# First raw-engine version of a four-layer pre-norm GNN: edge prep, node tables, windowed scatter by one-hot matmul, hand-built semaphores

A Trainium2 kernel in raw Bass, reviewed for correctness before it was run.

## The reference

~~~python
import numpy as np
import jax
import jax.numpy as jnp
def _softmax(x, axis=-1):
    return jax.nn.softmax(x, axis=axis)
def _gelu(x):
    return jax.nn.gelu(x, approximate=True)
def _silu(x):
    return jax.nn.silu(x)
def _sigmoid(x):
    return jax.nn.sigmoid(x)
def _layernorm(x, axis=-1, eps=1e-05):
    m = jnp.mean(x, axis=axis, keepdims=True)
    v = jnp.var(x, axis=axis, keepdims=True)
    return (x - m) / jnp.sqrt(v + eps)
def _scatter_add(tgt, idx, src, axis=0):
    return tgt.at[idx].add(src)
def _segment_sum(src, seg, n):
    return jax.ops.segment_sum(src, seg, n)
kernel_name = 'mk_gnn_preln_d4_gnn_r16_0a44e4'
def setup_inputs(seed: int=0):
    np.random.seed(seed)
    _w = jnp.asarray
    def _rec_inputs():
        import jax
        import jax.numpy as jnp
        _gk = jax.random.key(seed)
        x = -0.000202 + 1 * jax.random.normal(jax.random.fold_in(_gk, 1), (6250, 128), jnp.float32)
        src = jax.random.randint(jax.random.fold_in(_gk, 2), (200000,), 0, 6250, jnp.int32)
        dst = jnp.minimum((6250 * jax.random.uniform(jax.random.fold_in(_gk, 3), (200000,)) ** 2.0).astype(jnp.int32), 99999)
        _o = jnp.argsort(dst, stable=True)
        src = src[_o]
        dst = dst[_o]
        edge_type_8 = jax.random.randint(jax.random.fold_in(_gk, 13), (200000,), 0, 8, jnp.int32)
        edge_weight1 = jax.random.uniform(jax.random.fold_in(_gk, 14), (200000, 1), jnp.float32, 0.0, 0.999999)
        return (x, src, dst, edge_type_8, edge_weight1)
    x, src, dst, edge_type_8, edge_weight1 = _rec_inputs()
    def _L0_gnn_setup():
        import jax, jax.numpy as jnp
        import numpy as np
        N_NODES = 3125
        IN_CH = 128
        OUT_CH = 128
        N_EDGES = 40000
        key = jax.random.key(seed)
        k1, k2, k3, k4 = jax.random.split(key, 4)
        x = jax.random.normal(k1, (N_NODES, IN_CH), dtype=jnp.float32)
        edge_index = jax.random.randint(k2, (2, N_EDGES), 0, N_NODES, dtype=jnp.int64)
        bound = 1.0 / np.sqrt(2 * IN_CH)
        W = jax.random.uniform(k3, (OUT_CH, 2 * IN_CH), minval=-bound, maxval=bound, dtype=jnp.float32)
        b = jax.random.uniform(k4, (OUT_CH,), minval=-bound, maxval=bound, dtype=jnp.float32)
        return {'x': x, 'edge_index': edge_index, 'W': W, 'b': b}
    _L0_gnn_all = _L0_gnn_setup()
    _L0_gnn_in = {k: v for k, v in _L0_gnn_all.items() if k in ('W', 'b')}
    del _L0_gnn_all
    def _L1_gnn_setup():
        import jax, jax.numpy as jnp
        import numpy as np
        N_NODES = 3125
        N_EDGES = 50000
        IN_FEAT = 128
        OUT_FEAT = 128
        key = jax.random.key(seed)
        ks = jax.random.split(key, 9)
        s = 1.0 / np.sqrt(IN_FEAT)
        return {'x': jax.random.normal(ks[0], (N_NODES, IN_FEAT), dtype=jnp.float32), 'src': jax.random.randint(ks[1], (N_EDGES,), 0, N_NODES), 'dst': jax.random.randint(ks[2], (N_EDGES,), 0, N_NODES), 'W1': jax.random.uniform(ks[3], (IN_FEAT, OUT_FEAT), jnp.float32, -s, s), 'b1': jax.random.uniform(ks[4], (OUT_FEAT,), jnp.float32, -s, s), 'W2': jax.random.uniform(ks[5], (OUT_FEAT, 1), jnp.float32, -s, s), 'b2': jax.random.uniform(ks[6], (1,), jnp.float32, -s, s), 'W4': jax.random.uniform(ks[7], (IN_FEAT, OUT_FEAT), jnp.float32, -s, s), 'b4': jax.random.uniform(ks[8], (OUT_FEAT,), jnp.float32, -s, s)}
    _L1_gnn_all = _L1_gnn_setup()
    _L1_gnn_in = {k: v for k, v in _L1_gnn_all.items() if k in ('W1', 'b1', 'W2', 'b2', 'W4', 'b4')}
    del _L1_gnn_all
    def _L2_gnn_setup():
        import jax, jax.numpy as jnp
        import numpy as np
        N = 3125
        E = 50000
        D = 128
        EPS = 1e-12
        key = jax.random.key(seed)
        ks = jax.random.split(key, 8)
        x = jax.random.normal(ks[0], (N, D), dtype=jnp.float32)
        edge_index = jax.random.randint(ks[1], (2, E), 0, N, dtype=jnp.int64)
        s = 1.0 / np.sqrt(D)
        Wp = jax.random.uniform(ks[2], (D, D), jnp.float32, -s, s)
        bp = jax.random.uniform(ks[3], (D,), jnp.float32, -s, s)
        Wl = jax.random.uniform(ks[4], (D, D), jnp.float32, -s, s)
        bl = jax.random.uniform(ks[5], (D,), jnp.float32, -s, s)
        Wr = jax.random.uniform(ks[6], (D, D), jnp.float32, -s, s)
        return {'x': x, 'edge_index': edge_index, 'Wp': Wp, 'bp': bp, 'Wl': Wl, 'bl': bl, 'Wr': Wr}
    _L2_gnn_all = _L2_gnn_setup()
    _L2_gnn_in = {k: v for k, v in _L2_gnn_all.items() if k in ('Wp', 'bp', 'Wl', 'bl', 'Wr')}
    del _L2_gnn_all
    def _L3_gnn_setup():
        import jax, jax.numpy as jnp
        import numpy as np
        N_NODES = 625
        N_EDGES = 40000
        IN_FEAT = 128
        OUT_FEAT = 128
        NUM_RELS = 8
        key = jax.random.key(seed)
        ks = jax.random.split(key, 7)
        feat = jax.random.normal(ks[0], (N_NODES, IN_FEAT), dtype=jnp.float32)
        weight = jax.random.normal(ks[1], (NUM_RELS, IN_FEAT, OUT_FEAT), dtype=jnp.float32) * 0.05
        loop_weight = jax.random.normal(ks[2], (IN_FEAT, OUT_FEAT), dtype=jnp.float32) * 0.05
        norm = jax.random.uniform(ks[3], (N_EDGES, 1), dtype=jnp.float32)
        src = jax.random.randint(ks[4], (N_EDGES,), 0, N_NODES, dtype=jnp.int32)
        dst = jax.random.randint(ks[5], (N_EDGES,), 0, N_NODES, dtype=jnp.int32)
        etypes = jax.random.randint(ks[6], (N_EDGES,), 0, NUM_RELS, dtype=jnp.int32)
        return {'feat': feat, 'weight': weight, 'loop_weight': loop_weight, 'norm': norm, 'src': src, 'dst': dst, 'etypes': etypes}
    _L3_gnn_all = _L3_gnn_setup()
    _L3_gnn_in = {k: v for k, v in _L3_gnn_all.items() if k in ('weight', 'loop_weight')}
    del _L3_gnn_all
    return {'x': x, 'src': src, 'dst': dst, 'edge_type_8': edge_type_8, 'edge_weight1': edge_weight1, 'L0_gnn_W': _L0_gnn_in['W'], 'L0_gnn_b': _L0_gnn_in['b'], 'L1_gnn_W1': _L1_gnn_in['W1'], 'L1_gnn_b1': _L1_gnn_in['b1'], 'L1_gnn_W2': _L1_gnn_in['W2'], 'L1_gnn_b2': _L1_gnn_in['b2'], 'L1_gnn_W4': _L1_gnn_in['W4'], 'L1_gnn_b4': _L1_gnn_in['b4'], 'L2_gnn_Wp': _L2_gnn_in['Wp'], 'L2_gnn_bp': _L2_gnn_in['bp'], 'L2_gnn_Wl': _L2_gnn_in['Wl'], 'L2_gnn_bl': _L2_gnn_in['bl'], 'L2_gnn_Wr': _L2_gnn_in['Wr'], 'L3_gnn_weight': _L3_gnn_in['weight'], 'L3_gnn_loop_weight': _L3_gnn_in['loop_weight']}
def reference(x, src, dst, edge_type_8, edge_weight1, L0_gnn_W, L0_gnn_b, L1_gnn_W1, L1_gnn_b1, L1_gnn_W2, L1_gnn_b2, L1_gnn_W4, L1_gnn_b4, L2_gnn_Wp, L2_gnn_bp, L2_gnn_Wl, L2_gnn_bl, L2_gnn_Wr, L3_gnn_weight, L3_gnn_loop_weight):
    import jax
    import jax.numpy as jnp
    def _L0_gnn_ref(x, edge_index, W, b):
        import jax, jax.numpy as jnp
        import numpy as np
        N_NODES = 3125
        IN_CH = 128
        OUT_CH = 128
        N_EDGES = 40000
        src, dst = (edge_index[0], edge_index[1])
        neighbor_sum = jax.ops.segment_sum(x[src], dst, num_segments=x.shape[0])
        neighbor_count = jax.ops.segment_sum(jnp.ones((src.shape[0],), dtype=x.dtype), dst, num_segments=x.shape[0])
        neighbor_mean = neighbor_sum / jnp.clip(neighbor_count, 1.0)[:, None]
        h = jnp.concatenate([x, neighbor_mean], axis=-1)
        return h @ W.T + b
    def _L1_gnn_ref(x, src, dst, W1, b1, W2, b2, W4, b4):
        import jax, jax.numpy as jnp
        import numpy as np
        N_NODES = 3125
        N_EDGES = 50000
        IN_FEAT = 128
        OUT_FEAT = 128
        n_nodes = x.shape[0]
        theta = x[dst] - x[src]
        w = jax.nn.sigmoid(jax.nn.relu(theta @ W1 + b1) @ W2 + b2)
        w_theta = w * theta
        agg = jax.ops.segment_sum(w_theta, dst, num_segments=n_nodes)
        indeg = jax.ops.segment_sum(jnp.ones((dst.shape[0], 1), x.dtype), dst, num_segments=n_nodes)
        return agg + indeg * (x @ W4 + b4)
    def _L2_gnn_ref(x, edge_index, Wp, bp, Wl, bl, Wr):
        import jax, jax.numpy as jnp
        import numpy as np
        N = 3125
        E = 50000
        D = 128
        EPS = 1e-12
        src, dst = (edge_index[0], edge_index[1])
        n = x.shape[0]
        h = jax.nn.relu(x @ Wp.T + bp)
        msg = h[src]
        agg = jax.ops.segment_sum(msg, dst, num_segments=n)
        cnt = jax.ops.segment_sum(jnp.ones((msg.shape[0],), x.dtype), dst, num_segments=n)
        mean = agg / jnp.maximum(cnt, 1.0)[:, None]
        out = mean @ Wl.T + bl + x @ Wr.T
        out = jax.nn.elu(out)
        norm = jnp.sqrt(jnp.sum(out * out, axis=-1, keepdims=True))
        out = out / jnp.maximum(norm, EPS)
        return x + out
    def _L3_gnn_ref(feat, weight, loop_weight, norm, src, dst, etypes):
        import jax, jax.numpy as jnp
        import numpy as np
        N_NODES = 625
        N_EDGES = 40000
        IN_FEAT = 128
        OUT_FEAT = 128
        NUM_RELS = 8
        all_h = jnp.einsum('ni,rio->rno', feat, weight)
        msg = all_h[etypes, src] * norm
        h = jax.ops.segment_sum(msg, dst, num_segments=feat.shape[0])
        h = h + feat @ loop_weight
        return h
    edge_index = jnp.stack([src, dst])
    h = jnp.maximum(_layernorm(x, axis=-1), 0.0)
    x = x + _L0_gnn_ref(h, edge_index, L0_gnn_W, L0_gnn_b)
    h = jnp.maximum(_layernorm(x, axis=-1), 0.0)
    x = x + _L1_gnn_ref(h, src, dst, L1_gnn_W1, L1_gnn_b1, L1_gnn_W2, L1_gnn_b2, L1_gnn_W4, L1_gnn_b4)
    h = jnp.maximum(_layernorm(x, axis=-1), 0.0)
    x = x + _L2_gnn_ref(h, edge_index, L2_gnn_Wp, L2_gnn_bp, L2_gnn_Wl, L2_gnn_bl, L2_gnn_Wr)
    h = jnp.maximum(_layernorm(x, axis=-1), 0.0)
    x = x + _L3_gnn_ref(h, L3_gnn_weight, L3_gnn_loop_weight, edge_weight1, src, dst, edge_type_8)
    return x
_drawn_inputs = setup_inputs
def setup_inputs(seed=0):
    import zlib
    import numpy as np
    out = dict(_drawn_inputs(seed))
    spreads = {}
    factors = {'L1_gnn_b1': 27.253,
     'L2_gnn_Wp': 64.0,
     'L2_gnn_bp': 64.0,
     'L2_gnn_Wl': 64.0,
     'L2_gnn_bl': 64.0,
     'L2_gnn_Wr': 64.0,
     'L3_gnn_loop_weight': 4.156}
    for name, (base, spread) in spreads.items():
        noise = np.random.default_rng([zlib.crc32(name.encode()), seed]).standard_normal(out[name].shape)
        drawn = base * np.exp(spread * noise) if base else spread * noise
        out[name] = jnp.asarray(drawn.astype(out[name].dtype))
    for name, factor in factors.items():
        out[name] = (out[name] * factor).astype(out[name].dtype)
    return out
~~~

## The kernel

A first version; none has passed the check yet.

The kernel runs all four graph layers on one core with node features resident in SBUF. Each layer normalises the nodes, writes a per-node table to DRAM, gathers table rows per edge tile, and sums them with one-hot matmuls into a 64-node window that is added into a transposed accumulator. Because the edges are sorted by `dst`, four tiles of 128 edges share one window whose start is read at run time. Five instruction queues are built in one sequential pass, and every wait takes the counter value returned when its producer was appended.

~~~python
import concourse.bass as bass
from concourse import mybir
from concourse.alu_op_type import AluOpType as ALU
from contextlib import ExitStack
ACT = mybir.ActivationFunctionType
AXX = mybir.AxisListType.X
F32, I32, U32 = mybir.dt.float32, mybir.dt.int32, mybir.dt.uint32
P = 128
TPG = 4
WIN = 64
CH = 4
NSLOT = 7
EPS_LN, EPS_NORM = 1e-5, 1e-12
class Sem:
    def __init__(self, handle):
        self.handle, self.value = handle, 0
class Queue:
    def __init__(self):
        self.items = []
    def do(self, make, sem=None, by=1):
        if sem is None:
            self.items.append(lambda eng: make(eng))
            return None
        sem.value += by
        self.items.append(lambda eng: make(eng).then_inc(sem.handle, by))
        return sem.value
    def dma(self, make, sem):
        return self.do(make, sem, 16)
    def wait(self, sem, value):
        if value:
            self.items.append(lambda eng: eng.wait_ge(sem.handle, value))
    def emit(self, eng):
        for item in self.items:
            item(eng)
def gnn_program(nc, ins, out):
    x_in = ins["x"]
    n_nodes, d = x_in.shape
    n_edges = ins["src"].shape[0]
    n_rel = ins["L3_gnn_weight"].shape[0]
    assert d == P
    nb = -(-n_nodes // P)
    npad = nb * P
    nt = -(-n_edges // P)
    ng = -(-nt // TPG)
    nr = -(-nt // P)
    chunks = [(c, min(CH, nb - c)) for c in range(0, nb, CH)]
    full_tiles = n_edges // P
    rest_edges = n_edges - full_tiles * P
    last_rows = n_nodes - (nb - 1) * P
    with ExitStack() as ctx:
        def sb(name, shape, dt=F32):
            return ctx.enter_context(nc.sbuf_tensor(name, shape, dt))
        def sem(name):
            return Sem(ctx.enter_context(nc.semaphore(name)))
        def dram(name, shape, dt=F32):
            return nc.dram_tensor(name, shape, dt, kind="Internal").ap()
        tab_h = dram("tab_h", (npad, P))
        tab_ph = dram("tab_ph", (npad, 2 * P))
        tab_pb = dram("tab_pb", (npad, P))
        tab_m = dram("tab_m", (npad, P))
        tab_rel = dram("tab_rel", (npad * n_rel, P))
        dst_flat = dram("dst_flat", (nr * P * P,))
        x = sb("x", [P, nb, P])
        h = sb("h", [P, nb, P])
        acc = sb("acc", [P, 2, npad])
        rself = acc[:, 1, :].rearrange("p (b f) -> p b f", f=P)
        rows = sb("rows", [P, NSLOT, TPG, 2 * P])
        spare = rows[:, :, :, :].rearrange("p a b c -> p (a b c)")
        stage = spare[:, 0:2 * CH * P].rearrange("p (s b f) -> p s b f", s=2, f=P)
        stage2 = spare[:, 2 * CH * P:4 * CH * P].rearrange("p (s b f) -> p s b f", s=2, f=P)
        stage_rel = spare[:, 0:3 * n_rel * P].rearrange("p (s f) -> p s f", s=3)
        raw = acc[:, :, :].rearrange("p k n -> p (k n)")
        idx_src = sb("idx_src", [P, nr * P], U32)
        idx_rel = sb("idx_rel", [P, nr * P], U32)
        dst_rel = sb("dst_rel", [P, nr * P])
        wt = sb("wt", [P, nr * P])
        win_node = sb("win_node", [P, ng])
        base_row = sb("base_row", [1, ng])
        base_int = sb("base_int", [1, ng], I32)
        oneh = sb("oneh", [P, 3, TPG, WIN])
        onehT = sb("onehT", [WIN, 2, TPG * P])
        dst_bc = sb("dst_bc", [WIN, 3, TPG * P])
        pwin = sb("pwin", [WIN, 3, P])
        diff = sb("diff", [P, 2, TPG, P])
        zed = sb("zed", [P, 2, TPG])
        gate = sb("gate", [P, 2, TPG])
        hT = sb("hT", [P, 2, CH * P])
        stats = sb("stats", [P, nb, 6])
        mv = sb("mv", [P, nb, 2])
        std = sb("std", [P, nb])
        rstd = sb("rstd", [P, nb])
        indeg = sb("indeg", [P, nb])
        rdeg = sb("rdeg", [P, nb])
        sumw = sb("sumw", [P, nb])
        tmp = sb("tmp", [P, 2, CH, P])
        tmp2 = sb("tmp2", [P, 2, CH, P])
        nrm = sb("nrm", [P, nb])
        ident = sb("ident", [P, P])
        ones = sb("ones", [P, P])
        iota_w = sb("iota_w", [P, WIN])
        iota_p = sb("iota_p", [P, 1])
        eps_ln = sb("eps_ln", [P, 1])
        b2 = sb("b2", [P, 1])
        w0 = sb("w0", [P, 2 * P])
        w0a, w0b = sb("w0a", [P, P]), sb("w0b", [P, P])
        w1, w4 = sb("w1", [P, P]), sb("w4", [P, P])
        wp, wl, wr = sb("wp", [P, P]), sb("wl", [P, P]), sb("wr", [P, P])
        wpT, wlT, wrT = sb("wpT", [P, P]), sb("wlT", [P, P]), sb("wrT", [P, P])
        wrel = sb("wrel", [P, n_rel * P])
        wloop = sb("wloop", [P, P])
        bias0, bias1, bias4, biasp, biasl, w2 = (sb(n, [P, P]) for n in ("bias0", "bias1", "bias4", "biasp", "biasl", "w2"))
        junk = sb("junk", [P, 1])
        ps = [ctx.enter_context(nc.psum_tensor(f"ps{i}", [P, 512], F32)) for i in range(8)]
        ps_t, ps_m, ps_e, ps_a = ps[0:2], ps[2:4], ps[4:6], ps[6:8]
        s_const = sem("s_const")
        s_win = sem("s_win")
        s_wgt = sem("s_wgt")
        s_xin = sem("s_xin")
        s_pad = sem("s_pad")
        s_prep = sem("s_prep")
        s_prepT = sem("s_prepT")
        s_dstf = sem("s_dstf")
        s_ln = sem("s_ln")
        s_sqrt = sem("s_sqrt")
        s_h = sem("s_h")
        s_tr = sem("s_tr")
        s_hT = sem("s_hT")
        s_mm = sem("s_mm")
        s_node = sem("s_node")
        s_relu = sem("s_relu")
        s_tab = [sem(f"s_tab{i}") for i in range(3)]
        s_tab2 = [sem(f"s_tab2{i}") for i in range(2)]
        s_tabh = sem("s_tabh")
        s_zero = sem("s_zero")
        s_row = [sem(f"s_row{i}") for i in range(NSLOT)]
        s_one = sem("s_one")
        s_scat = sem("s_scat")
        s_add = sem("s_add")
        s_bc = [sem(f"s_bc{i}") for i in range(3)]
        s_pw = [sem(f"s_pw{i}") for i in range(3)]
        s_oneT = sem("s_oneT")
        s_exp = sem("s_exp")
        s_dif = sem("s_dif")
        s_gate = sem("s_gate")
        s_cnt = sem("s_cnt")
        s_out = sem("s_out")
        pe, dve, act, pool, sp = (Queue() for _ in range(5))
        pool.do(lambda e: e.memset(ident[:, :], 0.0), s_const)
        pool.do(lambda e: e.memset(ones[:, :], 1.0), s_const)
        pool.do(lambda e: e.memset(eps_ln[:, :], EPS_LN), s_const)
        pool.do(lambda e: e.iota(iota_w[:, :], [[1, WIN]], base=0, channel_multiplier=0,
                                 allow_small_or_imprecise_dtypes=True), s_const)
        n = pool.do(lambda e: e.iota(iota_p[:, :], [[1, 1]], base=0, channel_multiplier=1,
                                     allow_small_or_imprecise_dtypes=True), s_const)
        pool.wait(s_const, n)
        n_const = pool.do(lambda e: e.affine_select(
            out=ident[:, :], in_=ident[:, :], compare_op=ALU.not_equal, fill=1.0,
            base=0, pattern=[[-1, P]], channel_multiplier=1), s_const)
        rblk = nr * P
        raw_src = raw[:, 0 * rblk:1 * rblk].bitcast(I32)
        raw_dst = raw[:, 1 * rblk:2 * rblk].bitcast(I32)
        raw_typ = raw[:, 2 * rblk:3 * rblk].bitcast(I32)
        raw_wt = raw[:, 3 * rblk:4 * rblk]
        flt = h[:, :, :].rearrange("p b f -> p (b f)")
        f_src, f_dst, f_rel = (flt[:, i * rblk:(i + 1) * rblk] for i in range(3))
        assert 4 * rblk <= 2 * npad and 3 * rblk <= npad
        body = (nr - 1) * P
        tail = full_tiles - body
        pads = ((raw_src, 0), (raw_dst, -1), (raw_typ, 0), (raw_wt, 0))
        for v, fill in pads:
            n_pad = dve.do(lambda e, v=v, fill=fill: e.memset(v[:, body:rblk], fill), s_pad)
        sp.wait(s_pad, n_pad)
        for name, v in (("src", raw_src), ("dst", raw_dst), ("edge_type_8", raw_typ), ("edge_weight1", raw_wt)):
            a = ins[name]
            if len(a.shape) == 2:
                a = a.rearrange("n o -> (n o)")
            v3 = v.rearrange("p (b e) -> p b e", e=P)
            sp.dma(lambda e, a=a, v3=v3: e.dma_start(
                v3[:, 0:nr - 1, :], a[0:body * P].rearrange("(b p e) -> p b e", p=P, e=P)), s_win)
            sp.dma(lambda e, a=a, v3=v3: e.dma_start(
                v3[0:tail, nr - 1, :], a[body * P:full_tiles * P].rearrange("(p e) -> p e", e=P)), s_win)
            if rest_edges:
                n_win = sp.dma(lambda e, a=a, v3=v3: e.dma_start(
                    v3[tail:tail + 1, nr - 1, 0:rest_edges],
                    a[full_tiles * P:n_edges].rearrange("(p e) -> p e", p=1)), s_win)
        n_win = s_win.value
        dve.do(lambda e: e.memset(x[:, nb - 1, :], 0.0), s_pad)
        sp.wait(s_pad, s_pad.value)
        sp.dma(lambda e: e.dma_start(x[:, 0:nb - 1, :],
                                     x_in[0:(nb - 1) * P, :].rearrange("(b p) f -> p b f", p=P)), s_xin)
        n_xin = sp.dma(lambda e: e.dma_start(x[0:last_rows, nb - 1, :], x_in[(nb - 1) * P:n_nodes, :]), s_xin)
        for t, a in ((w0, ins["L0_gnn_W"]), (w1, ins["L1_gnn_W1"]), (w4, ins["L1_gnn_W4"]), (wp, ins["L2_gnn_Wp"]),
                     (wl, ins["L2_gnn_Wl"]), (wr, ins["L2_gnn_Wr"]), (wloop, ins["L3_gnn_loop_weight"])):
            act.dma(lambda e, t=t, a=a: e.dma_start(t[:, :], a), s_wgt)
        act.dma(lambda e: e.dma_start(wrel[:, :].rearrange("p (r o) -> p r o", r=n_rel),
                                      ins["L3_gnn_weight"].rearrange("r i o -> i r o")), s_wgt)
        for t, a in ((bias0, ins["L0_gnn_b"]), (bias1, ins["L1_gnn_b1"]), (bias4, ins["L1_gnn_b4"]),
                     (biasp, ins["L2_gnn_bp"]), (biasl, ins["L2_gnn_bl"]),
                     (w2, ins["L1_gnn_W2"].rearrange("n o -> (n o)")), (b2, ins["L1_gnn_b2"])):
            act.dma(lambda e, t=t, a=a: e.dma_start(t[:, :], a.partition_broadcast(P)), s_wgt)
        n_wgt = s_wgt.value
        dve.wait(s_win, n_win)
        dve.do(lambda e: e.tensor_copy(f_src, raw_src), s_prep)
        n_dst = dve.do(lambda e: e.tensor_copy(f_dst, raw_dst), s_prep)
        n = dve.do(lambda e: e.tensor_copy(f_rel, raw_typ), s_prep)
        dve.wait(s_prep, n)
        n_flt = dve.do(lambda e: e.scalar_tensor_tensor(out=f_rel, in0=f_src, scalar=float(n_rel), in1=f_rel,
                                                op0=ALU.mult, op1=ALU.add), s_prep)
        sp.wait(s_prep, n_dst)
        n_dstf = sp.dma(lambda e: e.dma_start(dst_flat.rearrange("(b p e) -> p b e", p=P, e=P),
                                     f_dst.rearrange("p (b e) -> p b e", e=P)), s_dstf)
        pe.wait(s_const, n_const)
        pe.wait(s_prep, n_flt)
        bank_free = {}
        k = 0
        for srcv, dstv in ((f_dst, dst_rel), (f_src, idx_src), (f_rel, idx_rel), (raw_wt, wt)):
            for b0 in range(0, nr, CH):
                m = min(CH, nr - b0)
                bank = ps_t[k % 2]
                pe.wait(s_prep, bank_free.get(k % 2, 0))
                for j in range(m):
                    blk = srcv[:, (b0 + j) * P:(b0 + j + 1) * P]
                    ins_ = (lambda e, bank=bank, j=j, blk=blk: e.transpose(bank[:, j * P:(j + 1) * P], blk, ident[:, :]))
                    n = pe.do(ins_, s_prepT) if j == m - 1 else pe.do(ins_)
                dve.wait(s_prepT, n)
                bank_free[k % 2] = dve.do(lambda e, bank=bank, b0=b0, m=m, dstv=dstv: e.tensor_copy(
                    dstv[:, b0 * P:(b0 + m) * P], bank[:, 0:m * P]), s_prep)
                k += 1
        n_tab = s_prep.value
        dve.wait(s_prep, n_tab)
        first = dst_rel[0:1, 0:ng * TPG].rearrange("p (g t) -> p g t", t=TPG)[:, :, 0]
        dve.do(lambda e: e.tensor_scalar(base_row[:, :], first, float(npad - WIN), None, ALU.min), s_prep)
        dve.wait(s_prep, s_prep.value)
        n_base = dve.do(lambda e: e.tensor_copy(base_int[:, :], base_row[:, :]), s_prep)
        pe.wait(s_prep, n_base)
        n = pe.do(lambda e: e.matmul(ps_t[0][:, 0:ng], ones[0:1, :], base_row[:, :], start=True, stop=True), s_prepT)
        dve.wait(s_prepT, n)
        gd = dst_rel[:, 0:ng * TPG].rearrange("p (g t) -> p g t", t=TPG)
        n = dve.do(lambda e: e.tensor_tensor(out=gd, in0=gd, in1=ps_t[0][:, 0:ng].unsqueeze(2).to_broadcast([P, ng, TPG]),
                                         op=ALU.subtract), s_prep)
        n_prep = dve.do(lambda e: e.tensor_scalar(win_node[:, :], ps_t[0][:, 0:ng], iota_p[:, 0:1], None, ALU.add), s_prep)
        pe.wait(s_wgt, n_wgt)
        for srcv, dstv in ((w0[:, 0:P], w0a), (w0[:, P:2 * P], w0b), (wp[:, :], wpT), (wl[:, :], wlT), (wr[:, :], wrT)):
            pe.wait(s_prep, s_prep.value)
            n = pe.do(lambda e, srcv=srcv: e.transpose(ps_t[1][:, 0:P], srcv, ident[:, :]), s_prepT)
            dve.wait(s_prepT, n)
            dve.do(lambda e, dstv=dstv: e.tensor_copy(dstv[:, :], ps_t[1][:, 0:P]), s_prep)
        n_prep = s_prep.value
        dve.wait(s_prep, n_prep)
        dve.wait(s_wgt, n_wgt)
        dve.wait(s_xin, n_xin)
        dve.wait(s_const, n_const)
        for q in (pe, act, pool, sp):
            q.wait(s_prep, n_prep)
        act.wait(s_wgt, n_wgt)
        act.wait(s_const, n_const)
        sp.wait(s_dstf, n_dstf)
        act.wait(s_dstf, n_dstf)
        n_zero = pool.do(lambda e: e.memset(acc[:, :, :], 0.0), s_zero)
        st = {"bank": 0}
        node_free = {}
        x_ready = {}
        def wait_free(q, key):
            for s, v in node_free.get(key, ()):
                q.wait(s, v)
        def layernorm(c, m):
            dve.wait(s_node, x_ready.get(c, 0))
            for b in range(c, c + m):
                n = dve.do(lambda e, b=b: e.bn_stats(stats[:, b, :], x[:, b, :]), s_ln)
            dve.wait(s_ln, n)
            for b in range(c, c + m):
                n = dve.do(lambda e, b=b: e.bn_aggr(mv[:, b, :], stats[:, b, :]), s_ln)
            act.wait(s_ln, n)
            n2 = act.do(lambda e: e.activation(std[:, c:c + m], mv[:, c:c + m, 1], ACT.Sqrt, bias=eps_ln[:, 0:1]), s_sqrt)
            dve.wait(s_ln, n)
            wait_free(dve, "h%d" % c)
            for b in range(c, c + m):
                n3 = dve.do(lambda e, b=b: e.tensor_scalar(h[:, b, :], x[:, b, :], mv[:, b, 0:1], None, ALU.subtract), s_ln)
            dve.wait(s_sqrt, n2)
            n4 = dve.do(lambda e: e.reciprocal(rstd[:, c:c + m], std[:, c:c + m]), s_ln)
            act.wait(s_ln, n4)
            for b in range(c, c + m):
                n = act.do(lambda e, b=b: e.activation(h[:, b, :], h[:, b, :], ACT.Relu, scale=rstd[:, b:b + 1]), s_h)
            return n
        def transposed(blocks, ready, slot):
            bank = ps_t[slot]
            for s, v in ready:
                pe.wait(s, v)
            wait_free(pe, "ps_t%d" % slot)
            for j, blk in enumerate(blocks):
                f = lambda e, j=j, blk=blk: e.transpose(bank[:, j * P:(j + 1) * P], blk, ident[:, :])
                n = pe.do(f, s_tr) if j == len(blocks) - 1 else pe.do(f)
            act.wait(s_tr, n)
            wait_free(act, "hT%d" % slot)
            m = len(blocks)
            n = act.do(lambda e: e.copy(hT[:, slot, 0:m * P], bank[:, 0:m * P]), s_hT)
            node_free["ps_t%d" % slot] = [(s_hT, n)]
            return n
        def product(slot, m, weight, ready):
            k = st["bank"] % 2
            st["bank"] += 1
            bank, key = ps_m[k], "ps_m%d" % k
            for s, v in ready:
                pe.wait(s, v)
            wait_free(pe, key)
            for j in range(m):
                f = lambda e, j=j: e.matmul(bank[:, j * P:(j + 1) * P], hT[:, slot, j * P:(j + 1) * P], weight[:, :],
                                            start=True, stop=True)
                n = pe.do(f, s_mm) if j == m - 1 else pe.do(f)
            return bank[:, 0:m * P].rearrange("p (b f) -> p b f", f=P), n, key
        def bcast(v, m):
            return v[:, :].unsqueeze(1).to_broadcast([P, m, P])
        def xadd(c, m, make):
            dve.wait(s_node, x_ready.get(c, 0))
            x_ready[c] = dve.do(make, s_node)
            return x_ready[c]
        tab_done = []
        deferred = []
        def table_write(make, s):
            n = sp.dma(make, s)
            tab_done.append((s, n))
            return n
        def rows_of(tab, c, m):
            return tab[c * P:(c + m) * P, :].rearrange("(b p) f -> p b f", p=P)
        def self_term(layer, c, m, slot, n_h, n_hT):
            xc = x[:, c:c + m, :]
            if layer == 0:
                v, n, key = product(slot, m, w0a, [(s_hT, n_hT)])
                node_free["hT%d" % slot] = [(s_mm, n)]
                dve.wait(s_mm, n)
                n = xadd(c, m, lambda e: e.tensor_tensor(out=xc, in0=v, in1=xc, op=ALU.add))
                node_free[key] = [(s_node, n)]
                xadd(c, m, lambda e: e.tensor_tensor(out=xc, in0=xc, in1=bcast(bias0, m), op=ALU.add))
            elif layer == 1:
                v, n, key = product(slot, m, w4, [(s_hT, n_hT)])
                node_free["hT%d" % slot] = [(s_mm, n)]
                dve.wait(s_mm, n)
                wait_free(dve, "tmp%d" % slot)
                n = dve.do(lambda e: e.tensor_tensor(out=tmp[:, slot, 0:m, :], in0=v, in1=bcast(bias4, m), op=ALU.add), s_node)
                node_free[key] = [(s_node, n)]
                dve.wait(s_node, n)
                dve.wait(s_node, x_ready.get(c, 0))
                for j in range(m):
                    n = dve.do(lambda e, j=j: e.scalar_tensor_tensor(
                        out=x[:, c + j, :], in0=tmp[:, slot, j, :], scalar=indeg[:, c + j:c + j + 1],
                        in1=x[:, c + j, :], op0=ALU.mult, op1=ALU.add), s_node)
                x_ready[c] = n
                node_free["tmp%d" % slot] = [(s_node, n)]
            elif layer == 2:
                v, n, key = product(slot, m, wrT, [(s_hT, n_hT)])
                node_free["hT%d" % slot] = [(s_mm, n)]
                dve.wait(s_mm, n)
                wait_free(dve, "sums_read")
                n = dve.do(lambda e: e.tensor_tensor(out=rself[:, c:c + m, :], in0=v, in1=bcast(biasl, m), op=ALU.add), s_node)
                node_free[key] = [(s_node, n)]
                dve.wait(s_h, n_h)
                n = xadd(c, m, lambda e: e.tensor_tensor(out=xc, in0=xc, in1=h[:, c:c + m, :], op=ALU.add))
                node_free["h%d" % c] = [(s_node, n)]
            else:
                v, n, key = product(slot, m, wloop, [(s_hT, n_hT)])
                node_free["hT%d" % slot] = [(s_mm, n)]
                dve.wait(s_mm, n)
                n = xadd(c, m, lambda e: e.tensor_tensor(out=xc, in0=v, in1=xc, op=ALU.add))
                node_free[key] = [(s_node, n)]
        def node_pre(layer, i, c, m):
            n_h = layernorm(c, m)
            slot = i % 2
            hc = h[:, c:c + m, :]
            blocks = [h[:, b, :] for b in range(c, c + m)]
            n_hT = transposed(blocks, [(s_h, n_h)], slot)
            node_free["h%d" % c] = [(s_tr, s_tr.value)]
            pe_ready = [(s_hT, n_hT)]
            if layer == 0:
                sp.wait(s_h, n_h)
                table_write(lambda e: e.dma_start(rows_of(tab_h, c, m), hc), s_tabh)
                node_free["h%d" % c] += [(s_tabh, s_tabh.value)]
            elif layer == 1:
                sp.wait(s_h, n_h)
                table_write(lambda e: e.dma_start(rows_of(tab_ph, c, m)[:, :, P:2 * P], hc), s_tabh)
                v, n, key = product(slot, m, w1, pe_ready)
                act.wait(s_mm, n)
                wait_free(act, "stage%d" % slot)
                na = act.do(lambda e: e.copy(stage[:, slot, 0:m, :], v), s_relu)
                dve.wait(s_mm, n)
                wait_free(dve, "stage2%d" % slot)
                nd = dve.do(lambda e: e.tensor_tensor(out=stage2[:, slot, 0:m, :], in0=v, in1=bcast(bias1, m), op=ALU.add), s_node)
                node_free[key] = [(s_relu, na), (s_node, nd)]
                sp.wait(s_relu, na)
                nt_ = table_write(lambda e: e.dma_start(rows_of(tab_ph, c, m)[:, :, 0:P], stage[:, slot, 0:m, :]), s_tab[slot])
                node_free["stage%d" % slot] = [(s_tab[slot], nt_)]
                sp.wait(s_node, nd)
                nt_ = table_write(lambda e: e.dma_start(rows_of(tab_pb, c, m), stage2[:, slot, 0:m, :]), s_tab2[slot])
                node_free["stage2%d" % slot] = [(s_tab2[slot], nt_)]
            elif layer == 2:
                v, n, key = product(slot, m, wpT, pe_ready)
                dve.wait(s_mm, n)
                wait_free(dve, "stage2%d" % slot)
                nd = dve.do(lambda e: e.tensor_tensor(out=stage2[:, slot, 0:m, :], in0=v, in1=bcast(biasp, m), op=ALU.add), s_node)
                node_free[key] = [(s_node, nd)]
                act.wait(s_node, nd)
                wait_free(act, "stage%d" % slot)
                na = act.do(lambda e: e.activation(stage[:, slot, 0:m, :], stage2[:, slot, 0:m, :], ACT.Relu), s_relu)
                node_free["stage2%d" % slot] = [(s_relu, na)]
                sp.wait(s_relu, na)
                nt_ = table_write(lambda e: e.dma_start(rows_of(tab_m, c, m), stage[:, slot, 0:m, :]), s_tab[slot])
                node_free["stage%d" % slot] = [(s_tab[slot], nt_)]
            else:
                half = n_rel * P // 2
                rel_rows = tab_rel.rearrange("(n r) f -> n (r f)", r=n_rel)
                for j in range(m):
                    b = c + j
                    sl = b % 3
                    wait_free(act, "rel%d" % sl)
                    wait_free(dve, "rel%d" % sl)
                    for part in range(2):
                        k = st["bank"] % 2
                        st["bank"] += 1
                        bank, key = ps_m[k], "ps_m%d" % k
                        pe.wait(s_hT, n_hT)
                        wait_free(pe, key)
                        n = pe.do(lambda e, j=j, part=part, bank=bank: e.matmul(
                            bank[:, 0:half], hT[:, slot, j * P:(j + 1) * P], wrel[:, part * half:(part + 1) * half],
                            start=True, stop=True), s_mm)
                        dstv = stage_rel[:, sl, part * half:(part + 1) * half]
                        if part == 0:
                            act.wait(s_mm, n)
                            na = act.do(lambda e, bank=bank, dstv=dstv: e.copy(dstv, bank[:, 0:half]), s_relu)
                            node_free[key] = [(s_relu, na)]
                        else:
                            dve.wait(s_mm, n)
                            nd = dve.do(lambda e, bank=bank, dstv=dstv: e.tensor_copy(dstv, bank[:, 0:half]), s_node)
                            node_free[key] = [(s_node, nd)]
                    sp.wait(s_relu, na)
                    sp.wait(s_node, nd)
                    nt_ = table_write(lambda e, b=b, sl=sl: e.dma_start(rel_rows[b * P:(b + 1) * P, :], stage_rel[:, sl, :]), s_tab[sl])
                    node_free["rel%d" % sl] = [(s_tab[sl], nt_)]
            self_term(layer, c, m, slot, n_h, n_hT)
        def node_post(layer, i, c, m, ready):
            xc = x[:, c:c + m, :]
            cols = [acc[:, 0, b * P:(b + 1) * P] for b in range(c, c + m)]
            k = st["bank"] % 2
            st["bank"] += 1
            bank, key = ps_m[k], "ps_m%d" % k
            for s, v in ready:
                pe.wait(s, v)
            wait_free(pe, key)
            weight = {0: w0b, 2: wlT}.get(layer)
            for j in range(m):
                if weight is None:
                    f = lambda e, j=j: e.transpose(bank[:, j * P:(j + 1) * P], cols[j], ident[:, :])
                else:
                    f = lambda e, j=j: e.matmul(bank[:, j * P:(j + 1) * P], cols[j], weight[:, :], start=True, stop=True)
                n = pe.do(f, s_mm) if j == m - 1 else pe.do(f)
            v = bank[:, 0:m * P].rearrange("p (b f) -> p b f", f=P)
            acc_read.append(n)
            slot = i % 2
            dve.wait(s_mm, n)
            if layer == 0:
                dve.wait(s_node, x_ready[c])
                for j in range(m):
                    n = dve.do(lambda e, j=j: e.scalar_tensor_tensor(
                        out=x[:, c + j, :], in0=v[:, j, :], scalar=rdeg[:, c + j:c + j + 1], in1=x[:, c + j, :],
                        op0=ALU.mult, op1=ALU.add), s_node)
                x_ready[c] = n
                node_free[key] = [(s_node, n)]
            elif layer == 1:
                dve.wait(s_node, x_ready[c])
                for j in range(m):
                    n = dve.do(lambda e, j=j: e.scalar_tensor_tensor(
                        out=x[:, c + j, :], in0=h[:, c + j, :], scalar=sumw[:, c + j:c + j + 1], in1=x[:, c + j, :],
                        op0=ALU.mult, op1=ALU.add), s_node)
                x_ready[c] = n
                n = xadd(c, m, lambda e: e.tensor_tensor(out=xc, in0=xc, in1=v, op=ALU.subtract))
                node_free[key] = [(s_node, n)]
                node_free["h%d" % c] = node_free["h%d" % c] + [(s_node, n)]
            elif layer == 2:
                o, o2 = tmp[:, slot, 0:m, :], tmp2[:, slot, 0:m, :]
                wait_free(dve, "tmp%d" % slot)
                for j in range(m):
                    n = dve.do(lambda e, j=j: e.scalar_tensor_tensor(
                        out=o[:, j, :], in0=v[:, j, :], scalar=rdeg[:, c + j:c + j + 1], in1=rself[:, c + j, :],
                        op0=ALU.mult, op1=ALU.add), s_node)
                node_free[key] = [(s_node, n)]
                dve.wait(s_node, n)
                n = dve.do(lambda e: e.tensor_scalar(o2, o, 0.0, None, ALU.min), s_node)
                act.wait(s_node, n)
                na = act.do(lambda e: e.activation(o2, o2, ACT.Exp), s_relu)
                n = dve.do(lambda e: e.tensor_scalar(o, o, 0.0, None, ALU.max), s_node)
                dve.wait(s_node, n)
                dve.wait(s_relu, na)
                n = dve.do(lambda e: e.scalar_tensor_tensor(out=o, in0=o2, scalar=-1.0, in1=o, op0=ALU.add, op1=ALU.add), s_node)
                dve.wait(s_node, n)
                n = dve.do(lambda e: e.tensor_tensor(out=o2, in0=o, in1=o, op=ALU.mult), s_node)
                dve.wait(s_node, n)
                n = dve.do(lambda e: e.tensor_reduce(out=nrm[:, c:c + m], in_=o2, axis=AXX, op=ALU.add), s_node)
                act.wait(s_node, n)
                na = act.do(lambda e: e.activation(nrm[:, c:c + m], nrm[:, c:c + m], ACT.Sqrt), s_relu)
                dve.wait(s_relu, na)
                n = dve.do(lambda e: e.tensor_scalar(nrm[:, c:c + m], nrm[:, c:c + m], EPS_NORM, None, ALU.max), s_node)
                dve.wait(s_node, n)
                n = dve.do(lambda e: e.reciprocal(nrm[:, c:c + m], nrm[:, c:c + m]), s_node)
                dve.wait(s_node, n)
                dve.wait(s_node, x_ready[c])
                for j in range(m):
                    n = dve.do(lambda e, j=j: e.scalar_tensor_tensor(
                        out=x[:, c + j, :], in0=o[:, j, :], scalar=nrm[:, c + j:c + j + 1], in1=x[:, c + j, :],
                        op0=ALU.mult, op1=ALU.add), s_node)
                x_ready[c] = n
                node_free["tmp%d" % slot] = [(s_node, n)]
            else:
                n = xadd(c, m, lambda e: e.tensor_tensor(out=xc, in0=v, in1=xc, op=ALU.add))
                node_free[key] = [(s_node, n)]
                sp.wait(s_node, n)
                last = c + m == nb
                full = m - 1 if last else m
                if full:
                    sp.dma(lambda e: e.dma_start(out[c * P:(c + full) * P, :].rearrange("(b p) f -> p b f", p=P),
                                                 x[:, c:c + full, :]), s_out)
                if last:
                    sp.dma(lambda e: e.dma_start(out[(nb - 1) * P:n_nodes, :], x[0:last_rows, nb - 1, :]), s_out)
        gcount = {"n": 0}
        slot_free = {}
        def edges(layer, n_zero):
            table, idx, width = {0: (tab_h, idx_src, P), 1: (tab_ph, idx_src, 2 * P),
                                 2: (tab_m, idx_src, P), 3: (tab_rel, idx_rel, P)}[layer]
            feat = slice(P, 2 * P) if layer == 1 else slice(0, P)
            for s, v in tab_done:
                pool.wait(s, v)
                if layer == 1:
                    sp.wait(s, v)
            del tab_done[:]
            tiles = [min(TPG, nt - g * TPG) for g in range(ng)]
            one_free, bc_free, oneT_free, exp_free, dif_free, gate_free, a_free = {}, {}, {}, {}, {}, {}, {}
            n_row, n_one, n_scat, n_bc, n_pw, n_oneT, n_exp, n_z, n_gate, n_sub = ({} for _ in range(10))
            sums = 2 if layer < 2 else 1
            def gather(g):
                sl = g % NSLOT
                for s, v in slot_free.get(sl, ()):
                    pool.wait(s, v)
                for t in range(tiles[g]):
                    col = g * TPG + t
                    n_row[g] = pool.dma(lambda e, t=t, col=col: e.indirect_dma_start(
                        out=rows[:, sl, t, 0:width], out_offset=None, in_=table[:, :],
                        in_offset=bass.IndirectOffsetOnAxis(ap=idx[:, col:col + 1], axis=0)), s_row[sl])
            def onehot(g):
                sl, m = g % 3, tiles[g]
                o = oneh[:, sl, 0:m, :]
                rel = dst_rel[:, g * TPG:g * TPG + m].unsqueeze(2).to_broadcast([P, m, WIN])
                if g >= 3:
                    dve.wait(s_scat, n_scat[g - 3])
                n = dve.do(lambda e: e.tensor_tensor(out=o, in0=iota_w[:, :].unsqueeze(1).to_broadcast([P, m, WIN]),
                                                     in1=rel, op=ALU.is_equal), s_one)
                if layer == 3:
                    dve.wait(s_one, n)
                    n = dve.do(lambda e: e.tensor_tensor(
                        out=o, in0=o, in1=wt[:, g * TPG:g * TPG + m].unsqueeze(2).to_broadcast([P, m, WIN]), op=ALU.mult), s_one)
                n_one[g] = n
            def scatter(g):
                sl, m = g % 3, tiles[g]
                bank = ps_a[g % 2]
                pe.wait(s_one, n_one[g])
                pe.wait(s_row[g % NSLOT], n_row[g])
                pe.wait(s_add, a_free.get(g % 2, 0))
                for t in range(m):
                    f = lambda e, t=t: e.matmul(bank[:, 0:WIN], rows[:, g % NSLOT, t, feat], oneh[:, sl, t, :],
                                                start=t == 0, stop=t == m - 1)
                    last = sums == 1 and t == m - 1
                    n = pe.do(f, s_scat) if last else pe.do(f)
                if sums == 2:
                    for t in range(m):
                        f = lambda e, t=t: e.matmul(bank[:, WIN:2 * WIN], ones[:, :], oneh[:, sl, t, :],
                                                    start=t == 0, stop=t == m - 1)
                        n = pe.do(f, s_scat) if t == m - 1 else pe.do(f)
                n_scat[g] = n
                slot_free[g % NSLOT] = [(s_scat, n)]
            def accumulate(g):
                dve.wait(s_scat, n_scat[g])
                if s_add.value:
                    dve.wait(s_add, s_add.value)
                def make(e):
                    start = e.value_load(base_int[0:1, g:g + 1], min_val=0, max_val=npad - WIN)
                    a = acc[:, 0:sums, bass.ds(start, WIN)]
                    v = ps_a[g % 2][:, 0:sums * WIN].rearrange("p (k w) -> p k w", k=sums)
                    return e.tensor_tensor(out=a, in0=a, in1=v, op=ALU.add)
                a_free[g % 2] = dve.do(make, s_add)
            def fetch_window(g):
                sl, m = g % 3, tiles[g]
                if g >= 3:
                    sp.wait(s_oneT, n_oneT[g - 3])
                    sp.wait(s_exp, n_exp[g - 3])
                n_bc[g] = sp.dma(lambda e: e.dma_start(
                    dst_bc[:, sl, 0:m * P], dst_flat[g * TPG * P:(g * TPG + m) * P].partition_broadcast(WIN)), s_bc[sl])
                def make(e):
                    start = e.value_load(base_int[0:1, g:g + 1], min_val=0, max_val=npad - WIN)
                    return e.dma_start(pwin[:, sl, :], tab_pb[bass.ds(start, WIN), :])
                n_pw[g] = sp.dma(make, s_pw[sl])
            def onehot_t(g):
                m = tiles[g]
                dve.wait(s_bc[g % 3], n_bc[g])
                if g >= 2:
                    dve.wait(s_exp, n_exp[g - 2])
                n_oneT[g] = dve.do(lambda e: e.tensor_scalar(
                    onehT[:, g % 2, 0:m * P], dst_bc[:, g % 3, 0:m * P], win_node[0:WIN, g:g + 1], None, ALU.is_equal), s_oneT)
            def spread(g):
                m = tiles[g]
                pe.wait(s_oneT, n_oneT[g])
                pe.wait(s_pw[g % 3], n_pw[g])
                if g >= 2:
                    pe.wait(s_dif, n_sub[g - 2])
                for t in range(m):
                    f = lambda e, t=t: e.matmul(ps_e[g % 2][:, t * P:(t + 1) * P], onehT[:, g % 2, t * P:(t + 1) * P],
                                                pwin[:, g % 3, :], start=True, stop=True)
                    n = pe.do(f, s_exp) if t == m - 1 else pe.do(f)
                n_exp[g] = n
            def logits(g):
                m, sl = tiles[g], g % 2
                dd = diff[:, sl, 0:m, :]
                dve.wait(s_exp, n_exp[g])
                dve.wait(s_row[g % NSLOT], n_row[g])
                n = dve.do(lambda e: e.tensor_tensor(
                    out=dd, in0=ps_e[sl][:, 0:m * P].rearrange("p (t f) -> p t f", f=P),
                    in1=rows[:, g % NSLOT, 0:m, 0:P], op=ALU.subtract), s_dif)
                n_sub[g] = n
                dve.wait(s_dif, n)
                n = dve.do(lambda e: e.scalar_tensor_tensor(out=dd, in0=dd, scalar=0.0, in1=bcast(w2, m),
                                                            op0=ALU.max, op1=ALU.mult), s_dif)
                dve.wait(s_dif, n)
                if g >= 2:
                    dve.wait(s_gate, n_gate[g - 2])
                n_z[g] = dve.do(lambda e: e.tensor_reduce(out=zed[:, sl, 0:m], in_=dd, axis=AXX, op=ALU.add), s_dif)
                act.wait(s_dif, n_z[g])
                if g >= 2:
                    act.wait(s_one, n_one2[g - 2])
                n_gate[g] = act.do(lambda e: e.activation(gate[:, sl, 0:m], zed[:, sl, 0:m], ACT.Sigmoid, bias=b2[:, 0:1]), s_gate)
            n_one2 = {}
            def weigh(g):
                m, sl = tiles[g], g % 3
                dve.wait(s_gate, n_gate[g])
                dve.wait(s_one, n_one[g])
                o = oneh[:, sl, 0:m, :]
                n_one[g] = dve.do(lambda e: e.tensor_tensor(
                    out=o, in0=o, in1=gate[:, g % 2, 0:m].unsqueeze(2).to_broadcast([P, m, WIN]), op=ALU.mult), s_one)
                n_one2[g] = n_one[g]
            dve.wait(s_zero, n_zero)
            if layer != 1:
                for g in range(ng):
                    gather(g)
                    onehot(g)
                    scatter(g)
                    if g >= 1:
                        accumulate(g - 1)
                accumulate(ng - 1)
            else:
                for g in range(ng + 2):
                    if g < ng:
                        gather(g)
                        fetch_window(g)
                        onehot_t(g)
                        onehot(g)
                        spread(g)
                    if 1 <= g <= ng:
                        logits(g - 1)
                        weigh_g = g - 1
                    if 2 <= g:
                        weigh(g - 2)
                        scatter(g - 2)
                    if 3 <= g:
                        accumulate(g - 3)
                weigh_last = ng - 1
                accumulate(ng - 1)
        acc_read = []
        def ones_sums(keep):
            pe.wait(s_add, s_add.value)
            wait_free(pe, "ps_t0")
            for b in range(nb):
                f = lambda e, b=b: e.matmul(ps_t[0][:, b:b + 1], acc[0:1, 1, b * P:(b + 1) * P], ones[0:1, 0:1], start=True, stop=True)
                n = pe.do(f, s_cnt) if b == nb - 1 else pe.do(f)
            dve.wait(s_cnt, n)
            if keep == "degree":
                n = dve.do(lambda e: e.tensor_copy(indeg[:, :], ps_t[0][:, 0:nb]), s_node)
                dve.wait(s_node, n)
                n = dve.do(lambda e: e.tensor_scalar(rdeg[:, :], indeg[:, :], 1.0, None, ALU.max), s_node)
                dve.wait(s_node, n)
                n = dve.do(lambda e: e.reciprocal(rdeg[:, :], rdeg[:, :]), s_node)
            else:
                n = dve.do(lambda e: e.tensor_copy(sumw[:, :], ps_t[0][:, 0:nb]), s_node)
            dve.wait(s_node, n)
            node_free["ps_t0"] = [(s_node, n)]
        for i, (c, m) in enumerate(chunks):
            node_pre(0, i, c, m)
        for layer in range(4):
            edges(layer, n_zero)
            if layer < 2:
                ones_sums(("degree", "gates")[layer])
                node_free["sums_read"] = [(s_cnt, s_cnt.value)]
            for i, (c, m) in enumerate(chunks):
                node_post(layer, i, c, m, [(s_add, s_add.value)])
                if layer < 3:
                    pool.wait(s_mm, acc_read[-1])
                    halves = 2 if layer == 0 else 1
                    if halves == 2:
                        pool.wait(s_cnt, s_cnt.value)
                    n_zero = pool.do(lambda e, c=c, m=m, halves=halves: e.memset(acc[:, 0:halves, c * P:(c + m) * P], 0.0), s_zero)
                    node_pre(layer + 1, i, c, m)
        sp.wait(s_out, s_out.value)
        block = ctx.enter_context(nc.Block())
        block.sync(lambda eng: sp.emit(eng))
        block.gpsimd(lambda eng: pool.emit(eng))
        block.scalar(lambda eng: act.emit(eng))
        block.vector(lambda eng: dve.emit(eng))
        block.tensor(lambda eng: pe.emit(eng))
_INS = ["x", "src", "dst", "edge_type_8", "edge_weight1", "L0_gnn_W", "L0_gnn_b", "L1_gnn_W1", "L1_gnn_b1",
        "L1_gnn_W2", "L1_gnn_b2", "L1_gnn_W4", "L1_gnn_b4", "L2_gnn_Wp", "L2_gnn_bp", "L2_gnn_Wl", "L2_gnn_bl",
        "L2_gnn_Wr", "L3_gnn_weight", "L3_gnn_loop_weight"]
def kernel(**inputs):
    import numpy as np
    import concourse.bacc as bacc
    from concourse.bass_utils import run_bass_kernel_spmd
    nc = bacc.Bacc("TRN2", target_bir_lowering=False, num_devices=1)
    arrays, args = {}, {}
    for name in _INS:
        a = np.ascontiguousarray(inputs[name])
        arrays["in_" + name] = a
        args[name] = nc.dram_tensor("in_" + name, a.shape, mybir.dt.from_np(a.dtype), kind="ExternalInput").ap()
    out = nc.dram_tensor("out_x", args["x"].shape, F32, kind="ExternalOutput").ap()
    gnn_program(nc, args, out)
    r = run_bass_kernel_spmd(nc, [arrays], core_ids=[0])
    return r.results[0]["out_x"]
~~~

## The check

The check is the build for the chip, then a run in the instruction-level simulator with its race detector on. The run must end, and the outputs must be finite and agree with the reference within bounds. The ways it can end:

A. it passes
B. a data race: two accesses to the same memory (SBUF, PSUM or DRAM) that nothing orders, a PSUM bank conflict among them
C. a semaphore race: a wait that different increments can meet, or an increment or clear that is not ordered with a wait and can change what the wait sees
D. deadlock or hang: instructions wait on each other for ever, whether the build finds the cycle, the simulator stops, or the run times out
E. NaN or inf turns up in an output or on the way
F. wrong values: finite, but they differ from the reference by more than the check allows
G. a read of memory that was never written or still holds another tile's data, or an access out of bounds
H. the build refuses the kernel: no space, an operand or instruction that the hardware rules do not allow, or a check of the builder such as low-precision accumulation
I. the chip stops the program with an error

## The review, before the run

**Sizes.** nb=49, npad=6272, nt=1563, ng=391 (last group 3 tiles), nr=13, 13 chunks. SBUF adds up to about 209.5 kB per partition against about 208 KiB usable. PSUM uses exactly eight banks. The largest counter is `s_row`, at about 14,336.

**Deadlock.** Every wait names a value already returned by `do`, so the queues have a topological order. In layer 1 the trips run to `ng + 2`. `scatter(g - 2)` precedes `accumulate(g - 3)`, and the last accumulate follows the loop. No dictionary key is missing.

**Lambdas.** Loop variables are bound as defaults or live in per-call frames. None is captured late.

**Prep.** The `raw` tails are memset before the loads, under `s_pad`. `f_dst` in `h` is read by the `dst_flat` DMA. DVE first overwrites that part (blocks 13 on) in chunk 3. By then it has waited on `s_sqrt` from ACT, which waited on `s_dstf`. Safe.

**Rings.**
- `rows` has seven slots guarded by `slot_free`. In layer 1, `scatter` follows `weigh`, hence also the `logits` read.
- `stage`, `stage2` and `stage_rel` alias slots 0–2. Pool waits for all of `tab_done` before it gathers over them.
- `oneh`, `onehT`, `pwin`, `dst_bc`, `gate` and `zed` each wait on their consumer two or three groups back.
- `acc` is zeroed after `acc_read`. `rself` is written after `sums_read`. Accumulates are serialised on `s_add`.
- Layer 1 leaves `s_tabh` out of `node_free["h"]`, but Pool's table waits order that read through the gathers.

**Values.** Near the end there are about 16 edges per node, so 512 edges span about 32 nodes and fit a 64-node window. The clip to npad-64 keeps slices in bounds. Pad edges have dst -1 and match nothing. Weight transposes, the gate algebra, ELU and normalisation match the reference. Pad node rows stay finite.

**DMA counters.** `s_win`, `s_wgt`, `s_xin` and `s_out` are only waited at their totals. `s_bc`, `s_pw`, `s_tab` and `s_tab2` are reused only after the earlier transfer was awaited.

`s_tabh` is different. In layer 0, SP issues 13 table writes on this one semaphore. Each is gated only by `sp.wait(s_h, n_h)`, never by the previous completion. `tab_done` keeps every intermediate value, and `for s, v in tab_done: pool.wait(s, v)` makes Pool wait for 16, 32, …, 208.

Nothing orders the second write after Pool's wait for 16 or after the first write's completion. Increments of write 2 can therefore help meet the wait meant for write 1. The DMA page of the Trainium skill says completion is not FIFO per issuing engine and asks for one semaphore per in-flight slot. The final wait for 208 protects the data, so values would be right, but the earlier waits are ambiguous. Layer 1 repeats this from 224 up, on both Pool and SP. This place deserves the least trust.

**PSUM in layer 1 `node_pre`.** ACT runs `e.copy(stage[:, slot, 0:m, :], v)` and DVE adds `bias1` from the same `v`. Both wait only on `s_mm`, so two engines read one bank unordered. The PSUM page of the skill counts read against read as a collision. The detector may or may not; it would come later than the `s_tabh` waits. Layer 3 splits the two readers over two banks.

**Same-engine order.** DVE RAW pairs have waits. In layer 2 `node_post`, the `ALU.max` write of `o` follows the `ALU.min` read of `o` with no wait. That is WAR on an in-order engine, a small risk.

**Build.** Compute operands start at partition 0, matmul outputs stay within one bank, and no DVE instruction takes two PSUM inputs. Nothing looks refused.

Chances: A 0.18, B 0.26, C 0.39, D 0.02, E 0.01, F 0.05, G 0.02, H 0.06, I 0.01.

Forecast: C

## The result

The version failed with a semaphore race.

~~~text
SemaphoreRace: Pool (I-7076) waits for semaphore $121 s_tabh >= 16, which can be met by SP (I-73) (incremented it to 16) and also by SP (I-75) (incremented it to 32): on hardware the wait may pass after either.
~~~

## The repair

A later version passed the same check. Against the failing version:

~~~diff
--- before.py
+++ after.py
@@ -314,11 +314,10 @@
             dve.wait(s_node, x_ready.get(c, 0))
             x_ready[c] = dve.do(make, s_node)
             return x_ready[c]
-        tab_done = []
-        deferred = []
+        tab_done = {}
         def table_write(make, s):
             n = sp.dma(make, s)
-            tab_done.append((s, n))
+            tab_done[s] = n
             return n
         def rows_of(tab, c, m):
             return tab[c * P:(c + m) * P, :].rearrange("(b p) f -> p b f", p=P)
@@ -373,7 +372,6 @@
             if layer == 0:
                 sp.wait(s_h, n_h)
                 table_write(lambda e: e.dma_start(rows_of(tab_h, c, m), hc), s_tabh)
-                node_free["h%d" % c] += [(s_tabh, s_tabh.value)]
             elif layer == 1:
                 sp.wait(s_h, n_h)
                 table_write(lambda e: e.dma_start(rows_of(tab_ph, c, m)[:, :, P:2 * P], hc), s_tabh)
@@ -381,7 +379,7 @@
                 act.wait(s_mm, n)
                 wait_free(act, "stage%d" % slot)
                 na = act.do(lambda e: e.copy(stage[:, slot, 0:m, :], v), s_relu)
-                dve.wait(s_mm, n)
+                dve.wait(s_relu, na)
                 wait_free(dve, "stage2%d" % slot)
                 nd = dve.do(lambda e: e.tensor_tensor(out=stage2[:, slot, 0:m, :], in0=v, in1=bcast(bias1, m), op=ALU.add), s_node)
                 node_free[key] = [(s_relu, na), (s_node, nd)]
@@ -524,11 +522,11 @@
             table, idx, width = {0: (tab_h, idx_src, P), 1: (tab_ph, idx_src, 2 * P),
                                  2: (tab_m, idx_src, P), 3: (tab_rel, idx_rel, P)}[layer]
             feat = slice(P, 2 * P) if layer == 1 else slice(0, P)
-            for s, v in tab_done:
+            for s, v in tab_done.items():
                 pool.wait(s, v)
                 if layer == 1:
                     sp.wait(s, v)
-            del tab_done[:]
+            tab_done.clear()
             tiles = [min(TPG, nt - g * TPG) for g in range(ng)]
             one_free, bc_free, oneT_free, exp_free, dif_free, gate_free, a_free = {}, {}, {}, {}, {}, {}, {}
             n_row, n_one, n_scat, n_bc, n_pw, n_oneT, n_exp, n_z, n_gate, n_sub = ({} for _ in range(10))
~~~

## Which parts matter

Each of these was run through the same check:

- only the part of the repair at lines 376 to 376 (from `node_free["h%d" % c] += [(s_tabh, s_tabh.value)]`) of the failing version: failed with a semaphore race, as before
- only the part of the repair at lines 384 to 384 (from `dve.wait(s_mm, n)`) of the failing version: failed with a semaphore race, as before
- only the part of the repair at lines 531 to 531 (from `del tab_done[:]`) of the failing version: failed with a semaphore race, as before
- the repair without its part at lines 376 to 376 (from `node_free["h%d" % c] += [(s_tabh, s_tabh.value)]`) of the failing version: passed the check
- the repair without its part at lines 384 to 384 (from `dve.wait(s_mm, n)`) of the failing version: failed with a data race ("PsumBankConflict: PSUM bank conflict (core 0): Activation READ(ps2) and the earlier DVE READ(ps2) both use PSUM bank 2, partitions 0-31, and nothing orders them: the earlier instruction is DVE instruction #1023 and engine Activation is only synchronized with DVE instructions through #1022. Two engines may not access one 2048-byte PSUM bank within the same 32-partition quadrant at the same time, reads included and whether or not their bytes overlap (here partitions 0-127 on DVE and 0-127 on Activation): the bank is one single-ported RAM per partition and ")

## Why

**The fault.** In layer 0, each pass of `node_pre` calls `table_write(lambda e: e.dma_start(rows_of(tab_h, c, m), hc), s_tabh)`. With 49 blocks in chunks of four there are 13 such DMAs, and they raise `s_tabh` to 16, 32, …, 208. From one to the next, SP waits only with `sp.wait(s_h, n_h)`, which says that `h` is ready. Nothing waits for the previous table write to finish, so several can be in flight on one semaphore.

`table_write` then does `tab_done.append((s, n))`, which keeps every intermediate value. `edges(0, …)` runs `for s, v in tab_done:` with `pool.wait(s, v)`, so Pool waits first for 16, then 32, and so on to 208.

The wait for 16 was meant for the first write. The second write is ordered neither after the first write's completion nor after Pool's wait, so its increments can reach the counter while Pool waits. The tool says this: `s_tabh >= 16` can be met by I-73, which took it to 16, and by I-75, which took it to 32. Only table writes raise `s_tabh`, so by those values the two are the writes of chunks 0 and 1.

**What the repair does.** `tab_done` becomes a dictionary, `tab_done[s] = n`, so only the last value per semaphore is kept. Pool now waits for 208 alone, which needs all 13 increments of 16 and can be met in only one way. The loop header changes to `tab_done.items()` to match, and layer 1's waits on both Pool and SP shrink the same way.

The failing version already contained the wait for 208, before any gather. The repair therefore removes waits that protected nothing. It does not add an order that the table data lacked.

**What the runs decide.**
- Dropping `node_free["h%d" % c] += [(s_tabh, s_tabh.value)]` alone fails as before, and the repair without that part passes. It has nothing to do with the fault. The code agrees: that entry is next used by DVE in layer 1's `layernorm`. By then DVE is behind accumulates that depend on gathers issued after Pool's wait for 208.
- The `tab_done.clear()` line alone fails as before. It only replaces `del tab_done[:]`, which does not fit a dictionary. `deferred = []` is never used.
- Changing `dve.wait(s_mm, n)` to `dve.wait(s_relu, na)` alone fails as before. The repair without it gets past the semaphore race and fails with a `PsumBankConflict` on `ps2`. This is a second, independent fault.

By elimination the dictionary cures the reported race. Its lines were not run alone.

**The second fault.** In layer 1's `node_pre`, ACT's `e.copy(stage[:, slot, 0:m, :], v)` and DVE's add of `bias1` both read the product bank `v`, and for that bank both waited only on `s_mm`. `ps2` is the first of the `ps_m` pair. With the new wait DVE reads after ACT. The matmul stays ordered before DVE, because ACT waited on `s_mm` first.

**Not settled.** The evidence does not show whether the intermediate waits of Pool and SP on `s_tab` and `s_tab2` would also have been refused, since the dictionary removes them too. It also does not show how the checker came to accept DVE's intermediate `s_tabh` waits.

## On a chip

The reported race would do no harm as coded: an early pass of the wait for 16 releases nothing, because Pool still waits for 208 before its first gather. The pattern is dangerous elsewhere, since the DMA page of the Trainium skill reports stale data on trn2 when two in-flight DMAs share a semaphore and an intermediate count is trusted. That no harm follows here rests on the code.

## The review in hindsight

The review was right. The deciding step was to ask what orders the second increment against a wait on the first: "Each is gated only by `sp.wait(s_h, n_h)`, never by the previous completion", together with the list that keeps every value. It also saw that the wait for 208 keeps the data safe, so it did not drift to wrong values.

It named the second fault as well, the ACT and DVE reads of one bank, and placed it after the `s_tabh` waits. Its "The detector may or may not" was a hedge; the run without that part of the repair shows that the detector refuses read against read.

One gap remains. It did not discuss DVE's own intermediate `s_tabh` waits, which come from the layer 0 line `node_free["h%d" % c] += [(s_tabh, s_tabh.value)]`. The run that kept them and took the rest of the repair passed the check.

## What to carry to other kernels

When several DMAs share a semaphore, list every value that any engine waits for. For each value below the total, check whether the next DMA is ordered after that wait or after the completion of the transfers that the value counts, or whether the waiter is already known to be past the value. If none of these holds, wait for the total alone, order the next DMA after the earlier one's completion, or give each transfer in flight its own semaphore. When two engines consume one matmul result, order their reads of the PSUM bank too: a shared wait on the matmul does not do it.
